# A change to a kernel

A Trainium2 kernel in raw Bass. Each change is traced through the code before it is run; then its result is given, and at the end why.

## The inputs

The reference program's inputs, by name, type and shape:

~~~text
L0_attn_a_x: float32 [16, 512, 128]
L0_attn_a_Wqk: float32 [128, 256]
L0_attn_a_bqk: float32 [256]
L0_attn_a_Wv: float32 [128, 128]
L0_attn_a_bv: float32 [128]
L0_attn_a_Wn: float32 [128, 16]
L0_attn_a_bn: float32 [16]
L0_attn_a_Wo: float32 [128, 128]
L0_attn_a_bo: float32 [128]
L0_attn_b_wq: float32 [128, 128]
L0_attn_b_bq: float32 [128]
L0_attn_b_wk: float32 [128, 128]
L0_attn_b_bk: float32 [128]
L0_attn_b_wv: float32 [128, 128]
L0_attn_b_bv: float32 [128]
L0_attn_b_wo: float32 [128, 128]
L0_attn_b_bo: float32 [128]
L0_ffn_router_w: float32 [128, 16]
L0_ffn_gate_w: float32 [16, 128, 128]
L0_ffn_up_w: float32 [16, 128, 128]
L0_ffn_down_w: float32 [16, 128, 128]
~~~

## The kernel

This version passes the check below. Parts that the changes do not touch are left out, as marked.

~~~python
from contextlib import ExitStack
import concourse.bass as bass
from concourse import mybir
F32 = mybir.dt.float32
BF16 = mybir.dt.bfloat16
I32 = mybir.dt.int32
U32 = mybir.dt.uint32
ALU = mybir.AluOpType
ACT = mybir.ActivationFunctionType
AX = mybir.AxisListType
P = 128
D = 128
H = 16
DH = D // H
GH = 4
NG = H // GH
E = 16
K = 2
B = 16
SEQ = 512
TB = SEQ // P
T = B * SEQ
NT = T // P
# ... lines 24 to 28 left out
GU = 2
# ... lines 30 to 33 left out
DUMMY = E * SPAN
UNSENT = DUMMY + UR
ZROW = UNITS * UR
# ... lines 37 to 42 stand in the diff
SCALE = float(DH) ** -0.5
LNMAX = -(-K * CAP // UR)
def build(nc, w, out):
    ctx = ExitStack()
    with ctx:
        def sb(name, shape, dt=F32):
            return ctx.enter_context(nc.sbuf_tensor(name, shape, dt))
# ... lines 50 to 55 left out
        qparts = [nc.dram_tensor(f"qparts{h}", [3, P, SEQ], BF16).ap() for h in range(2)]
        kparts = [nc.dram_tensor(f"kparts{h}", [3, P, SEQ], BF16).ap() for h in range(2)]
        xs = sb("xs", [P, NT, D])
# ... lines 59 to 65 left out
        a_wq = sb("a_wq", [P, D])
        a_wk = sb("a_wk", [P, D])
        a_wkv = sb("a_wkv", [P, 2 * D])
        a_wn = sb("a_wn", [P, E])
        a_wnr = sb("a_wnr", [P, D])
        a_wo = sb("a_wo", [P, D])
# ... lines 72 to 75 left out
        cols = sb("cols", [P, 6])
        a_kvb = sb("a_kvb", [P, 2 * D])
        b_qvb = sb("b_qvb", [P, 2 * D])
        a_bo = sb("a_bo", [P, D])
# ... lines 80 to 84 left out
        before = sb("before", [P, P], BF16)
        causal = sb("causal", [P, P])
        block8 = sb("block8", [P, P])
        headpos = sb("headpos", [P, H, DH])
        headof = sb("headof", [P, H])
        inhead = sb("inhead", [P, GH])
# ... lines 91 to 107 left out
        xna = sb("xna", [P, TB, D])
        xnT = sb("xnT", [P, SEQ])
        xnf = [sb(f"xnf{h}", [P, TB, D]) for h in range(2)]
        xfT = sb("xfT", [P, SEQ])
# ... lines 112 to 128 left out
        sval = sb("sval", [P, TB, K])
# ... lines 130 to 136 stand in the diff
        ntile = sb("ntile", [P, E])
# ... lines 138 to 153 left out
        tailf = sb("tailf", [P, E])
# ... lines 155 to 160 stand in the diff
        def carve(t, width, shapes):
            flat = t[:, :, :].rearrange("p h t -> p (h t)").bitcast(F32)
            at, views = 0, []
            for n, shape in enumerate(shapes):
# ... lines 165 to 170 left out
                if len(shape) == 3:
                    v = v.rearrange("p (a b c) -> p a b c", a=shape[0], b=shape[1])
                views.append(v)
# ... lines 174 to 199 stand in the diff
        mT = sb("mT", [H, SEQ])
        m8 = sb("m8", [H, SLOTU])
# ... lines 202 to 210 left out
        cxm = sb("cxm", [P, P])
# ... lines 212 to 225 stand in the diff
        s = {n: sem(n) for n in names.split()}
        block = ctx.enter_context(nc.Block())
        def tiles_of(b):
            return bass.ds(b * TB, TB)
        x_b = w["x"].rearrange("b (t p) d -> b p t d", p=P)
        out_b = out.rearrange("b (t p) d -> b p t d", p=P)
        WLOADS = 20
        def settle(eng):
            eng.sem_inc(s["settled"], 1)
        AHEAD = 16
        def each_batch(eng, body):
            body(0, 0, 0, last=False)
            with eng.Fori(0, B // 2 - 2) as i:
                body(2 * i + 1, i, 1)
                body(2 * i + 2, i + 1, 0)
            body(B - 3, B // 2 - 2, 1)
            body(B - 2, B // 2 - 1, 0, fetch=False)
            body(B - 1, B // 2 - 1, 1, next=False, fetch=False)
        @block.sync
        def _(sp):
            for h in range(2):
                sp.sem_inc(s[f"y_out{h}"], AHEAD)
            for dst, src in ((a_wq[:, :], w["a_Wqk"][:, 0:D]), (a_wk[:, :], w["a_Wqk"][:, D:2 * D]),
# ... lines 249 to 255 left out
                             (a_bo[:, :], w["a_bo"].rearrange("(a n) -> a n", a=1).to_broadcast([P, D])),
                             (rt_w[:, :], w["f_router"])):
# ... lines 258 to 267 stand in the diff
                             (b_wq[:, :], w["b_wqT"]), (b_wk[:, :], w["b_wkT"]),
                             (b_wqv[:, 0:D], w["b_wqT"]), (b_wqv[:, D:2 * D], w["b_wvT"]), (b_wo[:, :], w["b_woT"]),
                             (cols[:, 3:4], w["b_bq"].rearrange("(p a) -> p a", a=1)),
                             (cols[:, 4:5], w["b_bk"].rearrange("(p a) -> p a", a=1)),
                             (b_qvb[:, 0:D], w["b_bq"].rearrange("(a n) -> a n", a=1).to_broadcast([P, D])),
# ... lines 273 to 278 stand in the diff
            def experts(layer):
                sp.wait_ge(s["tables"], 2 * (layer + 1))
# ... lines 281 to 284 left out
                sp.wait_ge(s["zeroed"], 16 * (2 + E * (layer + 1)))
                for h in range(2):
                    sp.wait_ge(s[f"sent{h}"], 16 * TB * K * (B // 2) * (layer + 1))
                def load(g, r):
                    rows = [sp.value_load(table[0:1, bass.ds(g * GU + u, 1)], min_val=0, max_val=DUMMY) for u in range(GU)]
# ... lines 290 to 312 left out
                for h in range(2):
                    sp.wait_ge(s[f"y_out{h}"], AHEAD + 16 * (GROUPS // 2) * (layer + 1))
                sp.sem_inc(s["stored_all"], 1)
# ... lines 316 to 330 stand in the diff
                sp.dma_start(out_b[i], xs[:, tiles_of(i), :]).then_inc(s["x_out"], 16)
            sp.wait_ge(s["x_out"], 16 * B)
        @block.gpsimd
        def _(pool):
            pool.sem_inc(s["xnf_free"], 2)
# ... lines 336 to 338 left out
            pool.memset(zeros[:, :], 0.0).then_inc(s["consts1"], 1)
            pool.memset(block8[:, :], 1.0)
            pool.memset(causal[:, :], 1.0)
            pool.memset(before[:, :], 1.0)
# ... lines 343 to 349 stand in the diff
                pool.memset(kbase[:, :, k], float(CAP - 1 + k)).then_inc(s["ms0"], 1)
            pool.wait_ge(s["ms0"], K)
# ... lines 352 to 376 left out
            def send(g, i, h):
                pool.wait_ge(s["slots_ready"], g + 1)
                settle(pool)
                for j in range(TB):
                    for k in range(K):
                        pool.indirect_dma_start(
                            out=disp, out_offset=bass.IndirectOffsetOnAxis(ap=sli[h][:, K * j + k:K * j + k + 1], axis=0),
                            in_=xnf[h][:, j, :], in_offset=None, bounds_check=DUMMY - 1, oob_is_err=False,
                        ).then_inc(s[f"sent{h}"], 16)
                pool.wait_ge(s[f"sent{h}"], (i + 1) * 16 * TB * K)
                pool.sem_inc(s["xnf_free"], 1)
            def fetch(g, i, h):
# ... lines 389 to 396 left out
                pool.sem_inc(s["fetched"], 1)
            def add_bias(b, g, row):
                pool.wait_ge(s["att_xn_ready"], g + 1)
                settle(pool)
# ... lines 401 to 444 stand in the diff
            pool.wait_ge(s["stored_all"], 2)
            with pool.Fori(0, B // 2) as i:
                for h in range(2):
                    b = 2 * i + h
                    fetch(b + B, i + B // 2, h)
        @block.scalar
# ... lines 451 to 458 stand in the diff
                act.wait_ge(s[kind + "_tp_done"], n + 1)
                act.activation(dst[:, :], src[:, :], ACT.Copy).then_inc(s[kind + "_xT_ready"], 1)
            def route_exp(g):
# ... lines 462 to 480 stand in the diff
                    act.wait_ge(s["xe_tp"], g + 1 + base)
                    act.activation(xeT[h][:, :, :].rearrange("p j d -> p (j d)"), bank[0][:, :], ACT.Copy).then_inc(s["xeT_ready"], 1)
                def silu(g, h):
                    act.wait_ge(s["gu_done"], g + 1 + base)
                    for q in range(2):
                        src = bank[3 + 2 * h + q][:, :].rearrange("p (j n) -> p j n", j=2)[:, :, 0:D]
# ... lines 487 to 509 left out
            act.wait_ge(s["w_in2"], 16 * 13)
            def first_parts(n, k):
                act.wait_ge(s["bproj_done"], n + 1)
                act.activation(qT[:, :], bank[2][:, :], ACT.Identity, bias=cols[:, 3:4])
# ... lines 514 to 523 stand in the diff
                               accum_out=asum[:, 0:1]).then_inc(s["aexp_done"], 1)
            def finish(b):
                act.wait_ge(s["aeT_done"], b + 1)
                act.activation(aexpT[:, :], bank[0][:, :], ACT.Copy).then_inc(s["aeT_ready"], 1)
                turned(b + B, "ffn", xfT)
                route_exp(b + B)
            def body(b, u, h, last=True, next=True, fetch=True):
                if next:
                    turned(b + 1 + B, "att", xnT, bank[2])
                    first_parts(b + 1, 1 - h)
# ... lines 534 to 545 stand in the diff
            experts(1)
# ... lines 547 to 552 stand in the diff
                              AX.X, ALU.add).then_inc(s["consts3"], 1)
            def norm(b, n, dst, kind):
                rs, stats, moments = s[kind + "_rs"], s[kind + "_stats"], s[kind + "_moments"]
# ... lines 556 to 558 left out
                last.then_inc(stats, 1)
                dve.wait_ge(stats, n + 1)
# ... lines 561 to 584 left out
            def route_max(g, at):
                lg = at[:, 0:TB * E].rearrange("p (t e) -> p t e", e=E)
                dve.wait_ge(s["logits_done"], g + 1)
                dve.tensor_reduce(lmax[:, :], lg, AX.X, ALU.max).then_inc(s["lmax_done"], 1)
                dve.wait_ge(s["lmax_done"], g + 1)
                dve.tensor_tensor(lsub[:, :, :], lg, lmax[:, :].unsqueeze(2).to_broadcast([P, TB, E]),
                                  ALU.subtract).then_inc(s["lsub_done"], 1)
# ... lines 592 to 618 left out
            def route_rows(b, g, h, at):
# ... lines 620 to 636 left out
                dve.tensor_tensor(sgo[:, :, :], sval[:, :, :], kbase[:, :, :], ALU.add).then_inc(s["sgo_done"], 1)
                dve.wait_ge(s["sgo_done"], g + 1)
                dve.tensor_tensor(soff[:, :, :], sgo[:, :, :], keep[:, :, :], ALU.mult).then_inc(s["keep_done"], 1)
                dve.wait_ge(s["keep_done"], g + 1)
                dve.tensor_scalar(sli[h][:, :].rearrange("p (t k) -> p t k", k=K), soff[:, :, :], float(UNSENT), None,
                                  ALU.add).then_inc(s["slots_ready"], 1)
                dve.tensor_copy(expt[:, bass.ds(b * TB * K, TB * K)].rearrange("p (t k) -> p t k", k=K), topf[:, :, :])
                dve.tensor_scalar(sent[:, bass.ds(b * TB * K, TB * K)].rearrange("p (t k) -> p t k", k=K),
                                  soff[:, :, :], float(UNSENT), None, ALU.add).then_inc(s["w_ready"], 1)
            def norm_ffn(b, g, h):
# ... lines 647 to 682 stand in the diff
# ... lines 683 to 723 left out
                link(dve.tensor_reduce(shift[:, :], whose[:, :, :], AX.X, ALU.add))
                link(dve.scalar_tensor_tensor(out=shift[:, :], in0=sent[:, :], scalar=float(-ZROW), in1=shift[:, :],
# ... lines 726 to 733 stand in the diff
# ... lines 734 to 753 left out
            def add_choice(b, h, k, done):
                for j in range(TB):
                    xb = xs[:, b * TB + j, :]
# ... lines 757 to 828 left out
                dve.tensor_tensor(xb, xb, bank[1][:, :].rearrange("p (t d) -> p t d", t=TB), ALU.add).then_inc(s["x1_ready"], 1)
# ... lines 830 to 896 left out
        def _(pe):
            def turn(n, kind, src, dst=bank[0]):
                pe.wait_ge(s[kind + "_xn_ready"], n + 1)
                for j in range(TB):
                    last = pe.transpose(dst[:, j * P:(j + 1) * P], src[:, j, :], ident[:, :])
                last.then_inc(s[kind + "_tp_done"], 1)
            def logits(g, lg):
                pe.wait_ge(s["ffn_xT_ready"], g + 1)
                for j in range(TB):
                    last = pe.matmul(lg[:, j * E:(j + 1) * E], xfT[:, j * P:(j + 1) * P], rt_w[:, :], start=True, stop=True)
                last.then_inc(s["logits_done"], 1)
            def ranks(g, lg):
                pe.wait_ge(s["oneh_done"], g + 1)
                KE = K * E
                rk = lg[:, P:2 * P]
                pe.matmul(rk.rearrange("p (t n) -> p t n", n=KE), onesb[:, :],
                          ohsum[:, :].unsqueeze(1).to_broadcast([P, TB, KE]), start=True, stop=False)
                for j in range(TB - 1):
                    pe.matmul(lg[:, P + (j + 1) * KE:2 * P].rearrange("p (t n) -> p t n", n=KE), onesb[:, :],
                              oneh[:, j, :, :].rearrange("p k e -> p (k e)").unsqueeze(1).to_broadcast([P, TB - 1 - j, KE]),
                              start=False, stop=False)
                pe.matmul(rk, before[:, :], oneh[:, :, :, :].rearrange("p t k e -> p (t k e)"), start=False,
                          stop=True).then_inc(s["rank_done"], 1)
# ... lines 920 to 974 stand in the diff
# ... lines 975 to 978 left out
            def experts(layer):
                base = layer * GROUPS
                pe.wait_ge(s["tables"], 2 * (layer + 1))
                pe.wait_ge(s["w_in2"], 16 * 13)
# ... lines 983 to 1033 left out
            def project(n):
                pe.wait_ge(s["att_xT_ready"], n + B + 1)
# ... lines 1036 to 1042 stand in the diff
                last.then_inc(s["tokproj_done"], 1)
            def scores(b, h, n, first):
                t, m = n // (H // 2), n % (H // 2)
                if not (first and n < 2):
                    pe.wait_ge(s["bmax_done"], b * PAIRS + n - 1)
                for q in range(2):
                    last = pe.matmul(pair[n % 2][:, q, :], stackq[h][:, 2 * m + q, t * P:(t + 1) * P], stackk[h][:, 2 * m + q, :],
                                     start=True, stop=True)
                last.then_inc(s["bsc_done"], 1)
# ... lines 1052 to 1083 left out
            def scatter_context(b):
                pe.wait_ge(s["cw_ready"], b + 1)
                for t in range(TB):
# ... lines 1087 to 1093 stand in the diff
                        turn_largest(b - 1, 1 - h)
# ... lines 1095 to 1136 left out
            logits(b + B, bank[1])
# ... lines 1138 to 1144 stand in the diff
_SPREAD = {"b_wqT": "L0_attn_b_wq", "b_wkT": "L0_attn_b_wk", "b_bq": "L0_attn_b_bq", "b_bk": "L0_attn_b_bk"}
_TURNED = {"b_wvT": "L0_attn_b_wv", "b_woT": "L0_attn_b_wo"}
def kernel(**inputs):
# ... lines 1148 to 1150 left out
    arrays = {n: np.ascontiguousarray(inputs[src]) for n, src in _NAMES.items()}
    for n, src in _TURNED.items():
        arrays[n] = np.ascontiguousarray(np.asarray(inputs[src]).T)
    for n, src in _SPREAD.items():
# ... lines 1155 to 1161 stand in the diff
    build(nc, w, out)
    r = run_bass_kernel_spmd(nc, [{"in_" + n: a for n, a in arrays.items()}], core_ids=[0])
    return r.results[0]["out"]
~~~

## The check

Each version is built for the chip and then run in the instruction-level simulator with its race detector on. The run must end, and the outputs must be finite and agree with the reference within bounds. A version can fail by a data race, a semaphore race, a deadlock, NaN or inf, wrong values, a read of memory that it has not written, or a refusal by the build. The simulator fills memory that was never written with NaN and refuses most reads of bytes that still belong to an earlier tile. The race detector takes semaphore waits and drains, with what follows from them, as order. Queue order serves between TensorE's matmuls and transposes, except in the row-tile case below; on another engine it does not order a compute instruction's write after an earlier compute instruction's read, whatever the distance. It also counts as data races, when nothing orders them, two engines on one PSUM bank and 32-partition quadrant, reads included; two matmuls from different row tiles of one tiling mode into one bank and quadrant; and two Pool instructions in which different Q7 cores both read or both write the same 16 partitions, the cores being counted from each operand's start partition. A wait on an engine's compute instruction covers its earlier compute instructions. Most reads of SBUF or PSUM bytes last written under another tensor's name are refused, padding included.

## Change 1, to the kernel above

~~~diff
--- before.py
+++ after.py
@@ -37,6 +37,7 @@
 TOPU = 6
 PRODUCTS = ((0, 0), (0, 1), (0, 2), (1, 0), (1, 1), (1, 2), (2, 0), (2, 1))
 STACK = DH * len(PRODUCTS)
+UA = TB * NG
 PAIRS = TB * H // 2
 SLOTU = 8
 EPS = 1e-5
@@ -130,7 +131,9 @@
         sgo = sb("sgo", [P, TB, K])
         sli = [sb(f"sli{h}", [P, TB * K], I32) for h in range(2)]
         slg = [sb(f"slg{h}", [P, TB * K], I32) for h in range(2)]
-        yg = [sb(f"yg{h}", [P, TB * K, D]) for h in range(2)]
+        vmyg = sb("vmyg", [P, TB * GH * (D + DH)])
+        vm = vmyg[:, :].rearrange("p (t x) -> p t x", t=TB)
+        yg = [vmyg[:, h * TB * K * D:(h + 1) * TB * K * D].rearrange("p (j d) -> p j d", d=D) for h in range(2)]
         cnt = sb("cnt", [P, K, E])
         ntok = sb("ntok", [P, E])
         over = sb("over", [P, E, LNMAX])
@@ -155,6 +158,7 @@
         table = sb("table", [1, 2 * UNITS], I32)
         tails = sb("tails", [1, E], I32)
         part = [sb(f"part{x}", [P, 3, SEQ], BF16) for x in "qk"]
+        restq = sb("restq", [P, SEQ])
         restk = sb("restk", [P, SEQ])
         stackq = [sb(f"stackq{h}", [P, H, SEQ], BF16) for h in range(2)]
         stackk = [sb(f"stackk{h}", [P, H, SEQ], BF16) for h in range(2)]
@@ -174,26 +178,20 @@
                 at += size
             assert at <= width
             return views
-        pT = carve(stackk[0], H * SEQ // 2, [(NG, GH, P)] * 2)
         whose, = carve(stackk[0], H * SEQ // 2, [(NT * K, E)])
-        qm, = carve(stackq[0], H * SEQ // 2, [(GH, SEQ)])
         xe = carve(stackq[1], H * SEQ // 2, [(GT, D)] * NX)
         xeT = carve(stackq[1], H * SEQ // 2, [(NX * GT, D)] + [(GT, D)] * 2)[1:]
         sg = carve(stackq[1], H * SEQ // 2, [((NX + 2) * GT, D)] + [(GT, D)] * 2)[1:]
         hid, hidT, ye = (carve(stackk[1], H * SEQ // 2, [(max(1, 2 * n * GT), D)] + [(GT, D)] * 2)[1:] if n else
                          carve(stackk[1], H * SEQ // 2, [(GT, D)] * 2) for n in range(3))
         einv = sb("einv", [P, SEQ])
-        qT = sb("qT", [P, SEQ])
+        qTs = [sb(f"qT{h}", [P, SEQ]) for h in range(2)]
+        qT = qTs[0]
         kTs = [sb(f"kT{h}", [P, SEQ]) for h in range(2)]
-        kT = kTs[0]
-        selT = sb("selT", [P, TB, P])
-        sel = sb("sel", [P, SEQ])
-        aexp = sb("aexp", [P, SEQ])
-        aexpT = sb("aexpT", [P, SEQ])
+        pT = [sb(f"pT{n}", [P, GH, P]) for n in range(4)]
+        selT, sel, aexp, aexpT = pT[0], *(t[:, :, :].rearrange("p a b -> p (a b)") for t in pT[1:])
         toks = [sb(f"tok{h}", [P, TB, 2 * D]) for h in range(2)]
-        tok = toks[0]
         VSTEP = D + DH
-        vm, = carve(stackq[1], H * SEQ // 2, [(TB, GH * VSTEP)])
         stm = [sb(f"stm{h}", [P, D]) for h in range(2)]
         ctxT = sb("ctxT", [P, SEQ])
         smax = [sb(f"smax{h}", [P, TB, H]) for h in range(2)]
@@ -212,14 +210,14 @@
         cwo = sb("cwo", [P, D])
         pair = [ctx.enter_context(nc.psum_tensor(f"pair{i}", [P, 2, 512], F32)) for i in range(2)]
         bank = [pb(f"bank{i}") for i in range(4)] + [pair[i // 2][:, i % 2, :] for i in range(4)]
-        names = ("w_in w_in2 consts0 consts1 consts2 consts3 ms0 ms1 wnr x_in0 x_in1 bias_added " + " ".join(f"{k}_{n}" for k in ("att", "ffn") for n in "stats moments rs xn_ready tp_done xT_ready".split()) + " "
+        names = ("w_in w_in2 stacks_zero vm_zero consts0 consts1 consts2 consts3 ms0 ms1 wnr x_in0 x_in1 bias_added " + " ".join(f"{k}_{n}" for k in ("att", "ffn") for n in "stats moments rs xn_ready tp_done xT_ready".split()) + " "
                  ""
                  "x1_ready logits_done lmax_done lsub_done lexp_done lsum_done linv_done top_done topi_done topf_done oneh_done "
                  "rank_done rkoh_done rk_done ohnew_done ohsum_done keep_done sbase_done soff_done sval_done sgo_done slots_ready "
                  "w_ready sent0 sent1 counts_done tb table_done tables tails_in zeroed stored_all "
                  "xe_in0 xe_in1 xe_tp xeT_ready gu_done silu_done hid_done hid_tp hidT_ready y_done y_ready xe_in2 xe_in3 y_out0 y_out1 "
                  "slg_ready got0 got1 comb0 combined "
-                 "zeroed_k zeroed_q proj_done einv_ready qT_ready kT_ready qm_ready tok_ready vm_ready sc_done pT_ready state_done stm_ready ctx_done ctxT_ready o_done "
+                 "zeroed_k zeroed_q n_done q_done k_done kv_done einv_ready qT_ready kT_ready tok_ready vm_ready pv_done sc_done pT_ready state_done stm_ready ctxT_ready o_done "
                  "bproj_done tokproj_done btok_ready first_parts second_parts rest_ready third_parts parts_out0 parts_out1 stack_in0 stack_in1 bsc_done bmax_done mT_done mTs_done m8_done m8i_done m8f_done idg_done "
                  "idx_done idc_done sel_done qsel_done qsel_ready att_done amax_done aneg_done aexp_done aeT_done aeT_ready cx_done cx_ready "
                  "cw_done ainv_done cw_ready bo_done x_out settled xnf_free fetched")
@@ -258,10 +256,22 @@
                 sp.dma_start(dst, src).then_inc(s["w_in"], 16)
             for h in range(2):
                 sp.dma_start(xs[:, tiles_of(h), :], x_b[h]).then_inc(s[f"x_in{h}"], 16)
-            with sp.Fori(1, B // 2) as i:
-                for h in range(2):
-                    sp.wait_ge(s[f"x_in{h}"], i * 16)
-                    sp.dma_start(xs[:, tiles_of(2 * i + h), :], x_b[2 * i + h]).then_inc(s[f"x_in{h}"], 16)
+            def stacks(n, i, h):
+                sp.wait_ge(s["third_parts"], n + 1)
+                for dst, src in ((qparts[h], part[0]), (kparts[h], part[1])):
+                    sp.dma_start(dst.rearrange("c p t -> p c t"), src[:, :, :]).then_inc(s[f"parts_out{h}"], 16)
+                sp.wait_ge(s[f"parts_out{h}"], (i + 1) * 32)
+                for m, (cq, ck) in enumerate(PRODUCTS):
+                    rows = slice(m * DH, (m + 1) * DH)
+                    for stack, parts, c in ((stackq, qparts, cq), (stackk, kparts, ck)):
+                        sp.dma_start(stack[h][rows, :, :], parts[h][c].rearrange("(d h) t -> d h t", h=H)).then_inc(
+                            s[f"stack_in{h}"], 16)
+            def x_ahead(i, h):
+                sp.wait_ge(s[f"x_in{h}"], (i + 1) * 16)
+                sp.dma_start(xs[:, tiles_of(2 * i + 2 + h), :], x_b[2 * i + 2 + h]).then_inc(s[f"x_in{h}"], 16)
+            for h in range(2):
+                stacks(h, 0, h)
+                x_ahead(0, h)
             for dst, src in ((gu_w[:, :, 0:D], w["f_gate"].rearrange("e d h -> d e h")),
                              (gu_w[:, :, D:2 * D], w["f_up"].rearrange("e d h -> d e h")),
                              (dn_w[:, :, :], w["f_down"].rearrange("e d h -> d e h")),
@@ -273,6 +283,12 @@
                              (b_qvb[:, D:2 * D], w["b_bv"].rearrange("(a n) -> a n", a=1).to_broadcast([P, D])),
                              (b_bo[:, :], w["b_bo"].rearrange("(a n) -> a n", a=1).to_broadcast([P, D]))):
                 sp.dma_start(dst, src).then_inc(s["w_in2"], 16)
+            with sp.Fori(1, B // 2 - 1) as i:
+                for h in range(2):
+                    stacks(2 * i + h, i, h)
+                    x_ahead(i, h)
+            for h in range(2):
+                stacks(B - 2 + h, B // 2 - 1, h)
             sp.wait_ge(s["consts1"], 1)
             sp.dma_start(disp[DUMMY:DUMMY + UR, :].rearrange("(p a) d -> p (a d)", a=UT), zeros[:, :]).then_inc(s["zeroed"], 16)
             sp.dma_start(ybuf[ZROW:ZROW + P, :], zeros[:, 0:D]).then_inc(s["zeroed"], 16)
@@ -316,15 +332,7 @@
             experts(0)
             with sp.Fori(0, B // 2) as i:
                 for h in range(2):
-                    sp.wait_ge(s["third_parts"], 2 * i + h + 1)
-                    for dst, src in ((qparts[h], part[0]), (kparts[h], part[1])):
-                        sp.dma_start(dst.rearrange("c p t -> p c t"), src[:, :, :]).then_inc(s[f"parts_out{h}"], 16)
-                    sp.wait_ge(s[f"parts_out{h}"], (i + 1) * 32)
-                    for n, (cq, ck) in enumerate(PRODUCTS):
-                        rows = slice(n * DH, (n + 1) * DH)
-                        for stack, parts, c in ((stackq, qparts, cq), (stackk, kparts, ck)):
-                            sp.dma_start(stack[h][rows, :, :], parts[h][c].rearrange("(d h) t -> d h t", h=H)).then_inc(
-                                s[f"stack_in{h}"], 16)
+                    stacks(B + 2 * i + h, i + B // 2, h)
             experts(1)
             with sp.Fori(0, B) as i:
                 sp.wait_ge(s["combined"], i + 1 + B)
@@ -343,7 +351,7 @@
             pool.memset(headrow[:, :, :], 0.0)
             pool.memset(headpos[:, :, :], 0.0)
             pool.memset(ohsum[:, :], 0.0)
-            pool.memset(vm[:, :, :], 0.0)
+            pool.memset(vmyg[:, :], 0.0).then_inc(s["vm_zero"], 1)
             pool.memset(m8f[:, :], -1.0)
             for k in range(K):
                 pool.memset(ksign[:, :, k], 2.0 * k - 1.0)
@@ -401,44 +409,58 @@
                 xb = xs[:, tiles_of(b), :]
                 pool.tensor_tensor(xb, xb, row[:, :].unsqueeze(1).to_broadcast([P, TB, D]), ALU.add).then_inc(s["bias_added"], 1)
             pool.wait_ge(s["w_in"], 16 * 13)
-            with pool.Fori(0, B // 2) as i:
-                for h in range(2):
-                    b = 2 * i + h
-                    add_bias(b, b, a_bo)
-                    pool.wait_ge(s["tok_ready"], b + 1)
-                    settle(pool)
-                    for j in range(TB):
-                        dst = vm[:, j, :].rearrange("p (j x) -> p j x", x=VSTEP)[:, :, 0:D].rearrange(
-                            "p j (g y) -> p j g y", y=GH * DH)[:, :, :, 0:DH]
-                        src = tok[:, j, D:2 * D].rearrange("p (g j d) -> p j g d", g=NG, j=GH)
-                        last = pool.tensor_copy(dst, src)
-                    last.then_inc(s["vm_ready"], 1)
-                    send(b, i, h)
+            def rests(n, k, q):
+                pool.wait_ge(s["first_parts"], n + 1)
+                settle(pool)
+                pool.tensor_tensor(restq[:, :], qTs[q][:, :], part[0][:, 0, :], ALU.subtract)
+                pool.tensor_tensor(restk[:, :], kTs[k][:, :], part[1][:, 0, :], ALU.subtract).then_inc(s["rest_ready"], 1)
+                pool.wait_ge(s["second_parts"], n + 1)
+                settle(pool)
+                pool.tensor_tensor(part[0][:, 2, :], restq[:, :], part[0][:, 1, :], ALU.subtract)
+                pool.tensor_tensor(part[1][:, 2, :], restk[:, :], part[1][:, 1, :], ALU.subtract).then_inc(s["third_parts"], 1)
+            def masked_v(b, h, c, first=False):
+                pool.wait_ge(s["tok_ready"], 2 * b + 2)
+                if not first:
+                    pool.wait_ge(s["pv_done"], (b - 1) * UA + GH * (c + 1))
+                settle(pool)
+                dst = vm[:, c, :].rearrange("p (j x) -> p j x", x=VSTEP)[:, :, 0:D].rearrange(
+                    "p j (g y) -> p j g y", y=GH * DH)[:, :, :, 0:DH]
+                src = toks[h][:, c, D:2 * D].rearrange("p (g j d) -> p j g d", g=NG, j=GH)
+                pool.tensor_copy(dst, src).then_inc(s["vm_ready"], 1)
+            def attention_a(b, u, h, last=True, next=True, fetch=True):
+                if last:
+                    add_bias(b - 1, b - 1, a_bo)
+                if next:
+                    rests(b + 1, 0, 1 - h)
+                    for c in range(TB - 1):
+                        masked_v(b + 1, 1 - h, c)
+                if last:
+                    send(b - 1, u + h - 1, 1 - h)
+                if next:
+                    masked_v(b + 1, 1 - h, TB - 1)
+            rests(0, 0, 0)
+            pool.wait_ge(s["vm_zero"], 1)
+            for c in range(TB):
+                masked_v(0, 0, c, True)
+            each_batch(pool, attention_a)
+            add_bias(B - 1, B - 1, a_bo)
+            send(B - 1, B // 2 - 1, 1)
             pool.wait_ge(s["w_in2"], 16 * 13)
             pool.wait_ge(s["stored_all"], 1)
             fetch(0, 0, 0)
             pool.memset(stackk[1][STACK:P, :, :], 0.0)
             pool.memset(stackq[1][STACK:P, :, :], 0.0).then_inc(s["zeroed_q"], 1)
             fetch(1, 0, 1)
-            def rests(n, k):
-                pool.wait_ge(s["first_parts"], n + 1)
-                settle(pool)
-                pool.tensor_tensor(qT[:, :], qT[:, :], part[0][:, 0, :], ALU.subtract)
-                pool.tensor_tensor(restk[:, :], kTs[k][:, :], part[1][:, 0, :], ALU.subtract).then_inc(s["rest_ready"], 1)
-                pool.wait_ge(s["second_parts"], n + 1)
-                settle(pool)
-                pool.tensor_tensor(part[0][:, 2, :], qT[:, :], part[0][:, 1, :], ALU.subtract)
-                pool.tensor_tensor(part[1][:, 2, :], restk[:, :], part[1][:, 1, :], ALU.subtract).then_inc(s["third_parts"], 1)
             def body(b, u, h, last=True, next=True, fetch_=True):
                 if last:
                     add_bias(b - 1, b - 1 + B, b_bo)
                 if fetch_:
                     fetch(b + 2, u + 1, h)
                 if next:
-                    rests(b + 1, 1 - h)
+                    rests(b + 1 + B, 1 - h, 0)
                 if last:
                     send(b - 1 + B, u + h - 1 + B // 2, 1 - h)
-            rests(0, 0)
+            rests(B, 0, 0)
             each_batch(pool, lambda b, u, h, last=True, next=True, fetch=True: body(b, u, h, last, next, fetch))
             add_bias(B - 1, 2 * B - 1, b_bo)
             send(2 * B - 1, B - 1, 1)
@@ -451,8 +473,8 @@
         def _(act):
             act.sem_inc(s["hidT_ready"], 1)
             act.wait_ge(s["w_in"], 16 * 13)
-            act.activation(a_wnr[:, :].rearrange("p (h d) -> p h d", d=DH),
-                           a_wn[:, :].unsqueeze(2).to_broadcast([P, H, DH]), ACT.Copy).then_inc(s["wnr"], 1)
+            act.activation(a_wnr[:, :].rearrange("p (d h) -> p d h", h=H),
+                           a_wn[:, :].unsqueeze(1).to_broadcast([P, DH, H]), ACT.Copy).then_inc(s["wnr"], 1)
             act.activation(cols[:, 2:3], cols[:, 5:6], ACT.Copy, scale=-1.0).then_inc(s["wnr"], 1)
             act.wait_ge(s["wnr"], 2)
             def turned(n, kind, dst, src=bank[0]):
@@ -462,19 +484,34 @@
                 act.wait_ge(s["lsub_done"], g + 1)
                 act.activation(lexp[:, :, :], lsub[:, :, :], ACT.Exp).then_inc(s["lexp_done"], 1)
             act.wait_ge(s["consts3"], 1)
-            with act.Fori(0, B) as b:
-                turned(b, "att", xnT)
-                act.wait_ge(s["proj_done"], b + 1)
-                act.activation(einv[:, :], bank[5][:, :], ACT.Exp, bias=cols[:, 2:3], scale=-1.0).then_inc(s["einv_ready"], 1)
-                act.activation(kT[:, :], bank[6][:, :], ACT.Identity, bias=cols[:, 1:2]).then_inc(s["kT_ready"], 1)
+            def second_parts(n):
+                act.wait_ge(s["rest_ready"], n + 1)
+                act.activation(part[0][:, 1, :], restq[:, :], ACT.Copy)
+                act.activation(part[1][:, 1, :], restk[:, :], ACT.Copy).then_inc(s["second_parts"], 1)
+            def front_a(b, h):
+                turned(b, "att", xnT, bank[3])
+                act.wait_ge(s["n_done"], b + 1)
+                act.activation(einv[:, :], bank[3][:, :], ACT.Exp, bias=cols[:, 2:3], scale=-1.0).then_inc(s["einv_ready"], 1)
+                act.wait_ge(s["k_done"], b + 1)
+                act.activation(kTs[0][:, :], bank[3][:, :], ACT.Identity, bias=cols[:, 1:2])
+                act.activation(part[1][:, 0, :], bank[3][:, :], ACT.Identity, bias=cols[:, 1:2]).then_inc(s["kT_ready"], 1)
                 act.wait_ge(s["qT_ready"], b + 1)
-                for j in range(GH):
-                    last = act.activation(qm[:, j, :], qT[:, :], ACT.Copy, scale=inhead[:, j:j + 1])
-                last.then_inc(s["qm_ready"], 1)
-                act.wait_ge(s["ctx_done"], b + 1)
+                act.activation(part[0][:, 0, :], qTs[h][:, :], ACT.Copy).then_inc(s["first_parts"], 1)
+                second_parts(b)
+            def context_a(b):
+                act.wait_ge(s["pv_done"], b * UA + UA)
                 act.activation(ctxT[:, :], bank[1][:, :], ACT.Copy).then_inc(s["ctxT_ready"], 1)
-                turned(b, "ffn", xfT)
-                route_exp(b)
+            def attention_a(b, u, h, last=True, next=True, fetch=True):
+                if next:
+                    front_a(b + 1, 1 - h)
+                if last:
+                    turned(b - 1, "ffn", xfT)
+                    route_exp(b - 1)
+                context_a(b)
+            front_a(0, 0)
+            each_batch(act, attention_a)
+            turned(B - 1, "ffn", xfT)
+            route_exp(B - 1)
             def experts(layer):
                 base = layer * GROUPS
                 def xT(g, h):
@@ -514,10 +551,6 @@
                 act.activation(part[0][:, 0, :], bank[2][:, :], ACT.Identity, bias=cols[:, 3:4])
                 act.activation(kTs[k][:, :], bank[3][:, :], ACT.Identity, bias=cols[:, 4:5])
                 act.activation(part[1][:, 0, :], bank[3][:, :], ACT.Identity, bias=cols[:, 4:5]).then_inc(s["first_parts"], 1)
-            def second_parts(n):
-                act.wait_ge(s["rest_ready"], n + 1)
-                act.activation(part[0][:, 1, :], qT[:, :], ACT.Copy)
-                act.activation(part[1][:, 1, :], restk[:, :], ACT.Copy).then_inc(s["second_parts"], 1)
             def selected_exp(b):
                 act.wait_ge(s["aneg_done"], b + 1)
                 act.activation(aexp[:, :], bank[1][:, :], ACT.Exp, bias=aneg[:, 0:1], scale=SCALE,
@@ -534,12 +567,12 @@
                 if last:
                     selected_exp(b - 1)
                 if next:
-                    second_parts(b + 1)
+                    second_parts(b + 1 + B)
                 if last:
                     finish(b - 1)
             turned(B, "att", xnT, bank[2])
             first_parts(0, 0)
-            second_parts(0)
+            second_parts(B)
             each_batch(act, body)
             selected_exp(B - 1)
             finish(B - 1)
@@ -547,6 +580,9 @@
         @block.vector
         def _(dve):
             dve.sem_inc(s["y_ready"], 1)
+            for t in (*stackq, *stackk):
+                last = dve.memset(t[STACK:P, :, :], 0.0)
+            last.then_inc(s["stacks_zero"], 1)
             dve.wait_ge(s["consts2"], 1)
             dve.tensor_reduce(headof[:, :], headpos[:, :, :], AX.X, ALU.add)
             dve.tensor_reduce(inhead[:, :], block8[:, :].rearrange("p (g j d) -> p j g d", g=NG, j=GH)[:, :, :, 0],
@@ -647,36 +683,69 @@
                 dve.wait_ge(s["xnf_free"], g + 1)
                 norm(b, g, xnf[h], "ffn")
             dve.wait_ge(s["w_in"], 16 * 13)
-            with dve.Fori(0, B // 2) as i:
-                for h in range(2):
-                    b = 2 * i + h
-                    dve.wait_ge(s[f"x_in{h}"], 16 * i + 16)
-                    norm(b, b, xna, "att")
-                    dve.wait_ge(s["einv_ready"], b + 1)
-                    dve.scalar_tensor_tensor(out=qT[:, :], in0=bank[4][:, :], scalar=cols[:, 0:1], in1=einv[:, :],
-                                             op0=ALU.add, op1=ALU.mult).then_inc(s["qT_ready"], 1)
-                    bias = a_kvb[:, :].unsqueeze(1).to_broadcast([P, 2, 2 * D])
-                    dve.tensor_tensor(tok[:, 0:2, :], bank[7][:, :].rearrange("p (t n) -> p t n", t=2), bias, ALU.add)
-                    dve.tensor_tensor(tok[:, 2:4, :], bank[3][:, :].rearrange("p (t n) -> p t n", t=2), bias,
-                                      ALU.add).then_inc(s["tok_ready"], 1)
-                    for c in range(TB):
-                        if c:
-                            dve.wait_ge(s["state_done"], b * (TB - 1) + c)
-                            dve.tensor_tensor(stm[c % 2][:, :], bank[2][:, 0:D], block8[:, :], ALU.mult).then_inc(s["stm_ready"], 1)
-                        for g in range(NG):
-                            dve.wait_ge(s["sc_done"], (b * TB + c) * NG + g + 1)
-                            dve.tensor_tensor(pT[c % 2][:, g, :, :], bank[4 + g][:, :].rearrange("p (j t) -> p j t", j=GH),
-                                              causal[:, :].unsqueeze(1).to_broadcast([P, GH, P]),
-                                              ALU.mult).then_inc(s["pT_ready"], 1)
-                    dve.wait_ge(s["bias_added"], b + 1)
-                    dve.wait_ge(s["o_done"], b + 1)
-                    xb = xs[:, tiles_of(b), :]
-                    dve.tensor_tensor(xb, xb, bank[3][:, :].rearrange("p (t d) -> p t d", t=TB), ALU.add).then_inc(s["x1_ready"], 1)
-                    dve.wait_ge(s["x1_ready"], b + 1)
-                    norm_ffn(b, b, h)
-                    route_max(b, bank[2])
-                    route_top(b)
-                    route_rows(b, b, h, bank[2])
+            def norm_a(b, i, h):
+                dve.wait_ge(s[f"x_in{h}"], 16 * i + 16)
+                norm(b, b, xna, "att")
+            def scaled_q(b, h):
+                dve.wait_ge(s["einv_ready"], b + 1)
+                dve.wait_ge(s["q_done"], b + 1)
+                dve.scalar_tensor_tensor(out=qTs[h][:, :], in0=bank[0][:, :], scalar=cols[:, 0:1], in1=einv[:, :],
+                                         op0=ALU.add, op1=ALU.mult).then_inc(s["qT_ready"], 1)
+            def k_and_v(b, h, half):
+                dve.wait_ge(s["kv_done"], 2 * b + half + 1)
+                dve.tensor_tensor(toks[h][:, 2 * half:2 * half + 2, :], bank[3][:, :].rearrange("p (t n) -> p t n", t=2),
+                                  a_kvb[:, :].unsqueeze(1).to_broadcast([P, 2, 2 * D]), ALU.add).then_inc(s["tok_ready"], 1)
+            def masked_scores(b, n, first):
+                if not (first and n < 4):
+                    dve.wait_ge(s["pv_done"], b * UA + n - 3)
+                dve.wait_ge(s["sc_done"], b * UA + n + 1)
+                dve.tensor_tensor(pT[n % 4][:, :, :], bank[4 + n % 4].rearrange("p (j t) -> p j t", j=GH),
+                                  causal[:, :].unsqueeze(1).to_broadcast([P, GH, P]), ALU.mult).then_inc(s["pT_ready"], 1)
+            def masked_state(b, c):
+                dve.wait_ge(s["state_done"], b * (TB - 1) + c + 1)
+                dve.tensor_tensor(stm[c % 2][:, :].rearrange("p (h d) -> p h d", h=H),
+                                  bank[2][:, 0:D].rearrange("p (h d) -> p h d", h=H),
+                                  headof[:, :].unsqueeze(2).to_broadcast([P, H, DH]), ALU.mult).then_inc(s["stm_ready"], 1)
+            def residual_a(b):
+                dve.wait_ge(s["bias_added"], b + 1)
+                dve.wait_ge(s["o_done"], b + 1)
+                xb = xs[:, tiles_of(b), :]
+                dve.tensor_tensor(xb, xb, bank[0][:, :].rearrange("p (t d) -> p t d", t=TB), ALU.add).then_inc(s["x1_ready"], 1)
+                dve.wait_ge(s["x1_ready"], b + 1)
+            def attention_a(b, u, h, last=True, next=True, fetch=True):
+                for n in range(UA):
+                    masked_scores(b, n, not last)
+                    if n % NG == 2 and n // NG < TB - 1:
+                        masked_state(b, n // NG)
+                    if next and n == 2:
+                        scaled_q(b + 1, 1 - h)
+                    if last and n == 4:
+                        residual_a(b - 1)
+                        norm_ffn(b - 1, b - 1, 1 - h)
+                    if next and n == 6:
+                        k_and_v(b + 1, 1 - h, 0)
+                    if next and n == 8:
+                        k_and_v(b + 1, 1 - h, 1)
+                    if last and n == 9:
+                        route_max(b - 1, bank[0])
+                    if last and n == 11:
+                        route_top(b - 1)
+                    if fetch and n == 12:
+                        norm_a(b + 2, u + 1, h)
+                    if last and n == 14:
+                        route_rows(b - 1, b - 1, 1 - h, bank[0])
+            norm_a(0, 0, 0)
+            scaled_q(0, 0)
+            for half in range(2):
+                k_and_v(0, 0, half)
+            norm_a(1, 0, 1)
+            each_batch(dve, attention_a)
+            b = B - 1
+            residual_a(b)
+            norm_ffn(b, b, 1)
+            route_max(b, bank[0])
+            route_top(b)
+            route_rows(b, b, 1, bank[0])
             def tables(layer):
                 n = [layer * 17]
                 def link(ins):
@@ -726,8 +795,7 @@
                                               op0=ALU.add, op1=ALU.subtract))
                 link(dve.tensor_tensor(shift[:, :], shift[:, :], kept[:, :], ALU.mult))
                 if layer == 0:
-                    dve.memset(stackk[0][STACK:P, :, :], 0.0)
-                    dve.memset(stackq[0][STACK:P, :, :], 0.0).then_inc(s["zeroed_k"], 1)
+                    dve.memset(stackk[0][STACK:P, :, :], 0.0).then_inc(s["zeroed_k"], 1)
                 link(dve.tensor_scalar(slots[:, :], shift[:, :], float(ZROW), None, ALU.add))
             def experts(layer):
                 base = layer * GROUPS
@@ -920,55 +988,100 @@
             pe.wait_ge(s["consts3"], 1)
             pe.wait_ge(s["wnr"], 1)
             pe.wait_ge(s["w_in"], 16 * 13)
-            with pe.Fori(0, B // 2) as i:
-                for h in range(2):
-                    b = 2 * i + h
-                    turn(b, "att", xna)
-                    pe.wait_ge(s["att_xT_ready"], b + 1)
-                    pe.matmul(bank[5][:, :], a_wnr[:, :], xnT[:, :], start=True, stop=True)
-                    pe.matmul(bank[4][:, :], a_wq[:, :], xnT[:, :], start=True, stop=True)
-                    pe.matmul(bank[6][:, :], a_wk[:, :], xnT[:, :], start=True, stop=True)
-                    for j in range(TB):
-                        last = pe.matmul(bank[(7, 3)[j // 2]][:, j % 2 * 2 * D:(j % 2 + 1) * 2 * D], xnT[:, j * P:(j + 1) * P],
-                                         a_wkv[:, :], start=True, stop=True)
-                    last.then_inc(s["proj_done"], 1)
+            pe.wait_ge(s["stacks_zero"], 1)
+            def project_nq(b):
+                pe.wait_ge(s["att_xT_ready"], b + 1)
+                pe.matmul(bank[3][:, :], a_wnr[:, :], xnT[:, :], start=True, stop=True).then_inc(s["n_done"], 1)
+                pe.matmul(bank[0][:, :], a_wq[:, :], xnT[:, :], start=True, stop=True).then_inc(s["q_done"], 1)
+            def project_k(b):
+                pe.wait_ge(s["einv_ready"], b + 1)
+                pe.matmul(bank[3][:, :], a_wk[:, :], xnT[:, :], start=True, stop=True).then_inc(s["k_done"], 1)
+            def project_kv(b, half):
+                if half:
+                    pe.wait_ge(s["tok_ready"], 2 * b + 1)
+                else:
                     pe.wait_ge(s["kT_ready"], b + 1)
-                    pe.wait_ge(s["qm_ready"], b + 1)
-                    pe.wait_ge(s["tok_ready"], b + 1)
-                    def scores(c):
-                        for g in range(NG):
-                            rows = slice(32 * g, 32 * g + 32)
-                            if c:
-                                pe.wait_ge(s["pT_ready"], (b * TB + c - 1) * NG + g + 1)
-                            pe.matmul(bank[4 + g][:, :].rearrange("p (j t) -> p j t", j=GH), kT[rows, c * P:(c + 1) * P],
-                                      qm[rows, :, c * P:(c + 1) * P], start=True, stop=True).then_inc(s["sc_done"], 1)
-                    scores(0)
-                    for c in range(TB):
-                        ct = bank[1][:, c * P:(c + 1) * P]
-                        if c + 1 < TB:
-                            if c:
-                                pe.wait_ge(s["stm_ready"], b * (TB - 1) + c)
-                            pe.matmul(bank[2][:, 0:D], tok[:, c, 0:D], tok[:, c, D:2 * D], start=(c == 0), stop=True,
-                                      skip_group_check=True).then_inc(s["state_done"], 1)
-                            scores(c + 1)
-                        if c:
-                            pe.wait_ge(s["stm_ready"], b * (TB - 1) + c)
-                            pe.matmul(ct, stm[c % 2][:, :], qT[:, c * P:(c + 1) * P], start=True, stop=False, skip_group_check=True)
-                        pe.wait_ge(s["pT_ready"], (b * TB + c) * NG + NG)
-                        pe.wait_ge(s["vm_ready"], b + 1)
-                        for j in range(GH):
-                            for g in range(NG):
-                                last = pe.matmul(bank[1][32 * g:32 * g + 32, c * P:(c + 1) * P],
-                                                 vm[:, c, j * P + 32 * g:j * P + 32 * g + 32], pT[c % 2][:, g, j, :],
-                                                 start=(c == 0 and j == 0), stop=(j == GH - 1), skip_group_check=True)
-                    last.then_inc(s["ctx_done"], 1)
-                    pe.wait_ge(s["ctxT_ready"], b + 1)
-                    for j in range(TB):
-                        last = pe.matmul(bank[3][:, j * D:(j + 1) * D], ctxT[:, j * P:(j + 1) * P], a_wo[:, :], start=True, stop=True)
-                    last.then_inc(s["o_done"], 1)
-                    turn(b, "ffn", xnf[h])
-                    logits(b, bank[2])
-                    ranks(b, bank[2])
+                for j in range(2):
+                    t = 2 * half + j
+                    last = pe.matmul(bank[3][:, j * 2 * D:(j + 1) * 2 * D], xnT[:, t * P:(t + 1) * P], a_wkv[:, :],
+                                     start=True, stop=True)
+                last.then_inc(s["kv_done"], 1)
+            def scores_a(b, h, n, first):
+                c, g = n // NG, n % NG
+                if not (first and n < 4):
+                    pe.wait_ge(s["pT_ready"], b * UA + n - 3)
+                for j in range(GH):
+                    last = pe.matmul(bank[4 + n % 4][:, j * P:(j + 1) * P], stackk[h][:, GH * g + j, c * P:(c + 1) * P],
+                                     stackq[h][:, GH * g + j, c * P:(c + 1) * P], start=True, stop=True)
+                last.then_inc(s["sc_done"], 1)
+            def state(b, h, c):
+                if c:
+                    pe.wait_ge(s["stm_ready"], b * (TB - 1) + c)
+                else:
+                    pe.wait_ge(s["tok_ready"], 2 * b + 2)
+                pe.matmul(bank[2][:, 0:D], toks[h][:, c, 0:D], toks[h][:, c, D:2 * D], start=(c == 0), stop=True,
+                          skip_group_check=True).then_inc(s["state_done"], 1)
+            def values(b, h, n):
+                c, g = n // NG, n % NG
+                if g == 0 and c:
+                    pe.wait_ge(s["stm_ready"], b * (TB - 1) + c)
+                    pe.matmul(bank[1][:, c * P:(c + 1) * P], stm[(c - 1) % 2][:, :], qTs[h][:, c * P:(c + 1) * P],
+                              start=True, stop=False, skip_group_check=True)
+                pe.wait_ge(s["pT_ready"], b * UA + n + 1)
+                pe.wait_ge(s["vm_ready"], b * TB + c + 1)
+                for j in range(GH):
+                    last = pe.matmul(bank[1][32 * g:32 * g + 32, c * P:(c + 1) * P],
+                                     vm[:, c, j * P + 32 * g:j * P + 32 * g + 32], pT[n % 4][:, j, :],
+                                     start=(c == 0 and j == 0), stop=(j == GH - 1), skip_group_check=True)
+                last.then_inc(s["pv_done"], 1)
+            def out_a(b):
+                pe.wait_ge(s["ctxT_ready"], b + 1)
+                for j in range(TB):
+                    last = pe.matmul(bank[0][:, j * D:(j + 1) * D], ctxT[:, j * P:(j + 1) * P], a_wo[:, :], start=True, stop=True)
+                last.then_inc(s["o_done"], 1)
+            def attention_a(b, u, h, last=True, next=True, fetch=True):
+                pe.wait_ge(s[f"stack_in{h}"], (u + 1) * 32 * len(PRODUCTS))
+                for n in range(UA):
+                    scores_a(b, h, n, not last)
+                    if next and n == 0:
+                        turn(b + 1, "att", xna, bank[3])
+                    if next and n == 1:
+                        project_nq(b + 1)
+                    if next and n == 2:
+                        project_k(b + 1)
+                    if n == 2 and last:
+                        pe.wait_ge(s["ctxT_ready"], b)
+                    if n >= 2:
+                        values(b, h, n - 2)
+                    if n % NG == 1 and n // NG < TB - 1:
+                        state(b, h, n // NG)
+                    if last and n == 3:
+                        if next:
+                            pe.wait_ge(s["qT_ready"], b + 2)
+                        out_a(b - 1)
+                    if next and n == 5:
+                        project_kv(b + 1, 0)
+                    if next and n == 7:
+                        project_kv(b + 1, 1)
+                    if last and n == 7:
+                        turn(b - 1, "ffn", xnf[1 - h])
+                    if last and n == 8:
+                        logits(b - 1, bank[0])
+                    if last and n == 13:
+                        ranks(b - 1, bank[0])
+                values(b, h, UA - 2)
+                values(b, h, UA - 1)
+            turn(0, "att", xna, bank[3])
+            project_nq(0)
+            project_k(0)
+            for half in range(2):
+                project_kv(0, half)
+            each_batch(pe, attention_a)
+            b = B - 1
+            out_a(b)
+            turn(b, "ffn", xnf[1])
+            logits(b, bank[0])
+            ranks(b, bank[0])
             def tables(layer):
                 pe.wait_ge(s["ohsum_done"], B * (layer + 1))
                 pe.matmul(bank[1][:, 0:K * E], onesb[:, :], ohsum[:, :], start=True, stop=True).then_inc(s["counts_done"], 1)
@@ -1036,7 +1149,7 @@
                 pe.matmul(bank[2][:, :], b_wq[:, :], xnT[:, :], start=True, stop=True)
                 pe.matmul(bank[3][:, :], b_wk[:, :], xnT[:, :], start=True, stop=True).then_inc(s["bproj_done"], 1)
             def project_tokens(n):
-                pe.wait_ge(s["first_parts"], n + 1)
+                pe.wait_ge(s["first_parts"], n + B + 1)
                 for j in range(TB):
                     last = pe.matmul(bank[2 + j // 2][:, j % 2 * 2 * D:(j % 2 + 1) * 2 * D], xnT[:, j * P:(j + 1) * P],
                                      b_wqv[:, :], start=True, stop=True)
@@ -1087,7 +1200,7 @@
                     last = pe.matmul(bank[1][:, t * D:(t + 1) * D], sel[:, t * P:(t + 1) * P], cwo[:, :], start=True, stop=True)
                 last.then_inc(s["bo_done"], 1)
             def body(b, u, h, last=True, next=True, fetch=True):
-                pe.wait_ge(s[f"stack_in{h}"], (u + 1) * 32 * len(PRODUCTS))
+                pe.wait_ge(s[f"stack_in{h}"], (u + 1 + B // 2) * 32 * len(PRODUCTS))
                 for n in range(PAIRS):
                     scores(b, h, n, not last)
                     if last and n == 0:
@@ -1138,7 +1251,7 @@
             ranks(b + B, bank[1])
             tables(1)
             experts(1)
-_NAMES = {"x": "L0_attn_a_x", "a_Wqk": "L0_attn_a_Wqk", "a_bqk": "L0_attn_a_bqk", "a_Wv": "L0_attn_a_Wv", "a_bv": "L0_attn_a_bv",
+_NAMES = {"x": "L0_attn_a_x", "a_Wv": "L0_attn_a_Wv", "a_bv": "L0_attn_a_bv",
           "a_Wn": "L0_attn_a_Wn", "a_Wo": "L0_attn_a_Wo", "a_bo": "L0_attn_a_bo",
           "b_bv": "L0_attn_b_bv", "b_bo": "L0_attn_b_bo",
           "f_router": "L0_ffn_router_w", "f_gate": "L0_ffn_gate_w", "f_up": "L0_ffn_up_w", "f_down": "L0_ffn_down_w"}
@@ -1155,7 +1268,10 @@
         a = np.asarray(inputs[src])
         a = np.moveaxis(a.reshape((H, DH) + a.shape[1:]), 0, 1).reshape(a.shape)
         arrays[n] = np.ascontiguousarray(a.T)
-    arrays["a_bnr"] = np.repeat(np.asarray(inputs["L0_attn_a_bn"]), DH)
+    for n, src in (("a_Wqk", "L0_attn_a_Wqk"), ("a_bqk", "L0_attn_a_bqk")):
+        a = np.asarray(inputs[src])
+        arrays[n] = np.ascontiguousarray(np.moveaxis(a.reshape(a.shape[:-1] + (2, H, DH)), -1, -2).reshape(a.shape))
+    arrays["a_bnr"] = np.tile(np.asarray(inputs["L0_attn_a_bn"]), DH)
     nc = bacc.Bacc("TRN2", target_bir_lowering=False, num_devices=1)
     w = {n: nc.dram_tensor("in_" + n, a.shape, mybir.dt.from_np(a.dtype), kind="ExternalInput").ap() for n, a in arrays.items()}
     out = nc.dram_tensor("out", (B, SEQ, D), F32, kind="ExternalOutput").ap()
~~~

### Trace

1. Hunks in order.
- Constant `UA = TB*NG` = 16.
- `vmyg` holds `vm` and both `yg`. New `restq`, second `qTs`, four `pT` tensors. `selT, sel, aexp, aexpT` become views of `pT`. The carves `pT`, `qm` and `vm` go.
- Semaphores: new `stacks_zero vm_zero n_done q_done k_done kv_done pv_done`; `proj_done qm_ready ctx_done` go.
- SP: `stacks` and `x_ahead` now serve layer 0 too; `w_in2` loads follow the first two stacks.
- Pool: `rests`, `masked_v`, `attention_a`. ACT: `front_a`, `context_a`. DVE: early memsets and an interleaved `attention_a`. PE: scores from the stacks in banks 4–7, state in bank 2, context in bank 1, banks 0 and 3 shared.
- Layer 1 counts shift by B or B//2. The host permutes `a_Wqk`, `a_bqk`, and tiles `a_bnr`.

2. Space. `vmyg` is 4·4·136 = 2176 floats = 8704 B against 8192 for the old `yg`: +512. `restq` +2048, extra `qT` +2048; `pT` (8192) replaces four 2048 B tensors. Growth is 4608 B; the total cannot be formed from the printed lines. The `yg` halves end at float 2048, inside 2176.

3. First writes. Does PE read stack rows 64..127 (STACK = 8·8) before they are written? DVE memsets them in all four tensors and increments `stacks_zero`; PE has `pe.wait_ge(s["stacks_zero"], 1)`. Rows 0..63 arrive by 16 DMAs, 256 counts, matched by `(u + 1) * 32 * len(PRODUCTS)`. The padding of `vm` is zeroed by Pool, and `vm_zero` precedes `masked_v(0,...)`. After layer 0, `stackq[0]` has no carve left, so its rows stay zero and the dropped memset is not missed; `stackk[0]` held `whose` and is still re-zeroed, as are `stackq[1]` and `stackk[1]` on Pool.

4. `each_batch` with B=16: 0, then i=0..5 gives 1..12, then 13, 14, 15. `norm_a(b + 2, u + 1, h)` runs up to b=13, batch 15, i=7. `x_ahead` loads 2..15, each waiting for the previous transfer on its semaphore, so no wait is met by partial sums of two DMAs.

5. Is `part` overwritten while SP still copies it out? `front_a(b+1)` begins with `att_tp_done`, from PE `turn` in attention b, after PE waited `stack_in` of b. SP issued those loads only after `parts_out`. PE's wait on those loads therefore stands behind SP's `parts_out` wait, so that read is over. The same chain covers `kTs[0]`, `restq`, `restk` and DRAM `qparts[h]`.

6. Stack rewriting: `stacks(n+2)` needs `third_parts`, hence `n_done(n+2)`, which PE issues in attention n+1, after all scores of n. Ordered.

7. Bank 3 in attention b: transpose, ACT copy (`att_xT_ready`), n projection, `einv_ready`, k projection, `kT_ready`, half 0, `tok_ready` 2b+3, half 1, DVE read. The next `turn` waits `att_xn_ready`, from `norm_a` on DVE at n=12, after `k_and_v` at n=8; for b=0 `norm_a(1)` follows both halves. Closed.

8. Bank 0: q, then `out_a` after `qT_ready` b+2, residual, ffn transpose, logits, ranks. Could `project_nq` at n=1 of the next batch hit `route_rows`, done by DVE at n=14? Scores n=1 wait only for pT index 13, which is too early. But `values(b, h, UA - 1)` waits `pT_ready` for n=15, issued on DVE after `route_rows`. That line closes it.

9. Banks 4–7: scores n waits count b·16+n−3, meaning pT n−4 read the bank. `pT[n%4]` is rewritten only once `pv_done` reaches the same count. The exemption `first and n < 4` applies in batch 0 alone.

10. Bank 1 accumulation. For c=0 each g starts its own quadrant at j=0. For c≥1 the `stm` matmul starts over all four quadrants; the Trainium skill says that clears the whole bank's bits but not data. Values run in order of n, so the earlier column groups are complete and the current columns' bits are set anew before accumulation. ACT reads the bank after `pv_done` 16b+16, and PE waits `ctxT_ready` b at n=2. No group is left open.

11. Bank 2: `state(c)` waits `stm_ready` b·3+c; the next batch's c=0 write follows the wait for count 3b+3 in values n=12. `stm[0]` for c=2 is rewritten after `state_done` from PE n=9, past the read at values n=4 (PE n=6). `qTs[1-h]` is rewritten after `q_done(b+1)`, past the values of b−1. `toks[1-h]` is rewritten after `kv_done`, past `vm_ready` of b−1.

12. Deadlock, middle trip b. PE n=1 needs ACT xT; n=2 needs einv. DVE n=2 needs state (PE n=1), q_done and einv, then gives `qT_ready`; PE n=3 out_a proceeds; DVE n=4 residual needs `o_done` and Pool `add_bias(b-1)`, which is first in Pool's turn. DVE n=6 needs PE n=5; DVE n=8 needs PE n=7, where `project_kv` stands before the ffn `turn`. Logits at PE n=8 need ACT `turned`, behind `second_parts`, behind Pool `rests`; Pool got there since its previous `masked_v` needs only the finished b−1. `route_max` at n=9, `route_top` at n=11, ranks at PE n=13, `route_rows` at DVE n=14: each producer is earlier.

13. Pool: `masked_v(b+1, c=3)` comes after `send(b-1)`, which needs DVE n=14 of b. Does PE need it within b? Values of b use `vm_ready` b·4+c+1, from the previous turn. It also waits `pv_done` 16b+16, the end of b. No cycle. Chunk c waits `pv_done` b·16+4(c+1), exactly the readers of that chunk. `norm_ffn(b-1)` needs `xnf_free` b, so b−2 sends, finished in Pool's turn b−2.

14. DVE reuse of its own scratch: between the ffn norm at n=4 and the att norm at n=12 stand waits fed by PE after `ffn_xn_ready`; between n=12 and the next n=4 stands `sc_done` after the att `turn`. The inside of `norm` is left out.

15. Values. q, k and n weights now run d-major; stack loads read `"(d h) t -> d h t"`, matching. v stays head-major, so the state mask must be one where p%16 equals the column's head: `headof` replaces `block8`. The pattern of `headpos`, from which `headof` is reduced, is left out, but layer 1 uses the same spread layout. Wn broadcast as `p d h` and the tiled bias agree. Eight of nine bf16 products lose only a tiny term.

16. Layer 1: `rests(b+1+B,...)`, `second_parts(b+1+B)`, `first_parts` n+B+1, stacks B+n and `u+1+B//2` all include layer 0's counts (16 batches, 8 trips per h). ACT waits `rest_ready` in `second_parts(n)` before rewriting `qT`. The `pT` views used as `sel` and others keep one tensor name each. Remaining uses of removed names could only sit in left-out lines.

17. Forecast: no fault is met in the printed lines. The riskiest access is `project_nq` into bank 0 against the rank reads in `route_rows`, closed by the `pT_ready` wait in the final `values`. Residual risk lies in the unseen space total and omitted helpers. A pass is expected.

Verdict before the run: it passes the check (chance of passing: 77 in 100).

### Result

The version passed the check.

## Why change 1 passed

A near version failed with a data race:

~~~text
RaceCondition: Serialization hazard (Pool instruction with Q7 core 4 writing SBUF partitions 64-79 then Pool instruction with Q7 core 0 writing SBUF partitions 64-79): the earlier instruction is Pool instruction #15 and engine Pool is only synchronized with Pool instructions through #4 when the current instruction issues; two Q7 cores both reading, or both writing, the same 16 SBUF partitions at the same time can corrupt data and hang the Pool engine (seen on trn2 hardware). Make the Pool engine wait for the earlier instruction's completion before it issues the current one.
Earlier instruction:
[cut]
~~~

From that version to this one (the hunks that bear on the fault; 4 others are left out):

~~~diff
--- before.py
+++ after.py
@@ -353,7 +353,4 @@
             pool.memset(ohsum[:, :], 0.0)
             pool.memset(vmyg[:, :], 0.0).then_inc(s["vm_zero"], 1)
-            for t in (*stackq, *stackk):
-                last = pool.memset(t[STACK:P, :, :], 0.0)
-            last.then_inc(s["stacks_zero"], 1)
             pool.memset(m8f[:, :], -1.0)
             for k in range(K):
@@ -584,4 +581,7 @@
         def _(dve):
             dve.sem_inc(s["y_ready"], 1)
+            for t in (*stackq, *stackk):
+                last = dve.memset(t[STACK:P, :, :], 0.0)
+            last.then_inc(s["stacks_zero"], 1)
             dve.wait_ge(s["consts2"], 1)
             dve.tensor_reduce(headof[:, :], headpos[:, :, :], AX.X, ALU.add)
~~~

The easiest place to break was zeroing the stack rows from `STACK` = 8·8 = 64 upward. This version does it on the Vector engine with `last = dve.memset(t[STACK:P, :, :], 0.0)`, and PE waits for `stacks_zero` before it reads the stacks.

The near version issued the same four memsets on Pool, directly after `pool.memset(vmyg[:, :], 0.0)`. The check counts Q7 cores from each operand's start partition, and the message's core numbers fit that. A memset starting at partition 0 writes 64–79 with core 4; one starting at 64 writes them with core 0. The Trainium skill says consecutive Pool instructions are no barrier between cores.

The message has core 4 then core 0 on 64–79, with Pool synchronized only through #4 while the earlier write is #15. Core 0 on 64–79 needs an operand that starts at 64, as the stack memsets do; core 4 there needs one that starts at 0, such as the `vmyg` memset or another full-height one before it. Which of these is #15 is not shown, since the names are cut. Moving the four memsets to DVE removes those partition-64 Pool operands, so the Pool start-up memsets printed next to them have no such neighbour.

The later Pool memsets of `stackk[1]` and `stackq[1]` also stand in the passing kernel. Ahead of them, `send` waits for `slots_ready`, which DVE signals only after waiting for `bias_added`, so the earlier full-height Pool work printed is complete.

On a chip. No chip run of this version is shown, and a pass in the simulator leaves that open.

The trace in hindsight. The forecast was right. Step 3 decided the stack rows: it named the DVE memsets and the `stacks_zero` wait, but only as a first-write question. One phrase of step 1 is wrong, without effect on the verdict: `x_ahead` is called for layer 0 only, so it does not serve layer 0 "too". The recounts hold: 4608 B of growth, 256 counts for the 16 stack loads of a batch, batches 1..12 inside the loop, and pT index 13 for the early scores wait.

The gap is that no step compared Pool operands' start partitions, although step 3 noted that `stackq[1]` and `stackk[1]` are re-zeroed on Pool. The pass settles for the check the doubts of steps 2, 14 and 15 about the space total, the inside of `norm` and the pattern of `headpos` behind `headof`, all of which rested on left-out lines.

To carry over. When a change adds memsets or other compute on Pool over a partition range that does not start where its Pool neighbours' operands start, count the Q7 cores from each operand's start and look for a completion wait between the two; otherwise the same 16 partitions can be written by two cores at once.
